# A change to a kernel

A Trainium2 kernel in Tile for eight cores. Each change is traced through the code before it is run; then its result is given, and at the end why.

## The inputs

From the reference program:

~~~python
kernel_name = 'mk_xattn_ffn_d1_seqx_r4_4ace4d'
~~~

The reference program's inputs, by name, type and shape, before any split over the cores:

~~~text
x: bfloat16 [32, 100, 256]
ctx_768: bfloat16 [32, 361, 192]
L0_xattn_ln1_g: bfloat16 [256]
L0_xattn_ln1_b: bfloat16 [256]
L0_xattn_ln2_g: bfloat16 [192]
L0_xattn_ln2_b: bfloat16 [192]
L0_xattn_Wq: bfloat16 [256, 256]
L0_xattn_bq: bfloat16 [256]
L0_xattn_Wk: bfloat16 [192, 256]
L0_xattn_bk: bfloat16 [256]
L0_xattn_Wv: bfloat16 [192, 256]
L0_xattn_bv: bfloat16 [256]
L0_xattn_Wo: bfloat16 [256, 256]
L0_xattn_bo: bfloat16 [256]
L0_ffn_ws1: bfloat16 [256, 256]
L0_ffn_bs1: bfloat16 [256]
L0_ffn_ws2: bfloat16 [256, 256]
L0_ffn_bs2: bfloat16 [256]
L0_ffn_We1: bfloat16 [31, 256, 256]
L0_ffn_Be1: bfloat16 [31, 256]
L0_ffn_We2: bfloat16 [31, 256, 256]
L0_ffn_Be2: bfloat16 [31, 256]
L0_ffn_Wr: bfloat16 [256, 31]
L0_ffn_br: bfloat16 [31]
~~~

## The kernel

This version passes the check below.

~~~python
import concourse.bass as bass
from concourse import mybir
from concourse.masks import make_identity
AF = mybir.ActivationFunctionType
OP = mybir.AluOpType
AX = mybir.AxisListType
BF = mybir.dt.bfloat16
F32 = mybir.dt.float32
NB = 4
TB = 100
NT = NB * TB
PARTS = [(0, 2), (2, 4)]
D = 256
DC = 192
S = 361
KP = (121, 120, 120)
KO = (240, 0, 120)
E = 31
EPS = 1e-5
SELN = 8
CORES = ("core_a", "core_b", "hbm")
ORDER = """
D D D D D D xs0 xs1 fwk xa0 xa1 cs02 wkT:A cs01 fwq D rx0 cs00 ca01 ca02 ca00 wqT:A sel cs10 pe cs12 rc0 A1 ce vf
xh1:V pc nb0 ca10 am1:A cq ch01:P ch02:V D A0 ch00:A ca12 cs11 pv xh0:V am0:A ca11 kv D D fx0 xs3 rc1 kvb fc0
cs31 xT0:A pk xa3 nb1 cs20 cT0:A ch12:P q01 ch11:V q00 kb:V qo01:A ch10:V fwv qo00:V xk1 fc1 wvT:A cs30 sc0
ca20 xk0 ca30 cT1:A cs22 pb xs2 xk2 nm0 fb sc1 bg0:A bT xk3 ca22 ex0 xa2 cs32 nm1 bg1:A rx1 D D ft0 rs0 ca32
ex1 ca31 pT0:V cs21 D D mi0 rc3 ca21 rs1 ft1 xh2:V uT0:A xh3:V pT1:A D po0 fx1 xn0 mi1 rc2 xT1:A nb3 ns0 uT1:A
D q10 ch30:V ch31:A q11 na0 ch32:V po1 qo10:A nb2 qo11:V ch21:P r20 D fc3 xn1 ch20:A xb0 ch22:A ns1 D fz0 re0
cT3:V zT0:A fc2 na1 sc3 r21 cT2:V xb1 D sc2 nm3 re1 fz1 nm2 zT1:A D lm0 ex2 f0_31 ex3 m80 rs2 ft2 ls0 f0_0 gt0
th0 pT2:V g0_31 ft3 rs3 rt0 mi2 f0_1 pT3:V gf0 uT2:V mi3 gT0:V po2 sp0 uT3:V G0_0 g0_0 xn2 po3 ns2 s0_31 g0_1
xn3 f0_2 h0_0 f0_3 g0_2 ns3 f0_4 h0_1 s0_0 g0_3 na2 f0_5 na3 sq00 g0_4 G0_2 s0_1 r22 h0_2 g0_5 f0_6 sq01 h0_3
s0_2 g0_6 xb2 f0_7 r23 G0_4 g0_7 fz2 s0_3 sq02 h0_4 zT2:A f0_8 xb3 s0_4 h0_5 re2 g0_8 fz3 f0_9 zT3:V re3 G0_6
g0_9 lm1 h0_6 s0_5 m81 h0_7 s0_6 f0_10 ls1 gt1 th1 h0_8 s0_7 rt1 g0_10 s0_8 f0_11 f0_12 g0_11 yb0 f0_13 h0_9
g0_12 h0_10 gf1 s0_9 gT1 h0_11 s0_10 sp1 g0_13 h0_12 s0_11 f0_14 h0_13 s0_12 g0_14 f0_15 s0_13 h0_14 g0_15
f0_16 s0_14 sq10 h0_15 g0_16 f0_17 s0_15 h0_16 g0_17 sq11 f0_18 s0_16 h0_17 g0_18 sq12 f0_19 s0_17 h0_18 g0_19
f0_20 s0_18 h0_19 g0_20 f0_21 s0_19 h0_20 g0_21 f0_22 s0_20 h0_21 g0_22 f0_23 s0_21 h0_22 g0_23 f0_24 s0_22
h0_23 g0_24 f0_25 s0_23 h0_24 g0_25 f0_26 s0_24 h0_25 g0_26 f0_27 s0_25 h0_26 g0_27 f0_28 s0_26 h0_27 g0_28
f0_29 s0_27 h0_28 g0_29 f0_30 f1_31 h0_29 g0_30 f1_0 s0_28 g1_31 h0_30 f1_1 g1_0 s0_29 f1_2 g1_1 h1_0 f1_3
s0_30 g1_2 h1_1 f1_4 yc00 ya00 h1_2 f1_5 g1_3 yc01 to00 ya01 ob00 f1_6 g1_4 h1_3 to01 s1_31 g1_5 ob01 f1_7 h1_4
s1_0 g1_6 h1_5 f1_8 g1_7 h1_6 f1_9 s1_1 g1_8 h1_7 f1_10 s1_2 g1_9 h1_8 f1_11 g1_10 h1_9 s1_3 f1_12 g1_11 h1_10
f1_13 s1_4 g1_12 h1_11 f1_14 g1_13 s1_5 h1_12 f1_15 g1_14 h1_13 f1_16 s1_6 g1_15 h1_14 f1_17 g1_16 s1_7 h1_15
f1_18 g1_17 h1_16 f1_19 s1_8 g1_18 h1_17 f1_20 s1_9 g1_19 h1_18 f1_21 g1_20 h1_19 f1_22 s1_10 g1_21 h1_20 f1_23
yb1 g1_22 h1_21 s1_11 f1_24 g1_23 h1_22 f1_25 s1_12 g1_24 h1_23 f1_26 g1_25 s1_13 h1_24 f1_27 g1_26 h1_25 s1_14
f1_28 g1_27 h1_26 s1_15 g1_28 f1_29 h1_27 s1_16 g1_29 h1_28 f1_30 s1_17 g1_30 h1_29 s1_18 s1_19 h1_30 s1_20
s1_21 s1_22 s1_23 s1_24 s1_25 s1_26 s1_27 s1_28 s1_29 s1_30 sb1_19 sb1_20 ya10 sb1_21 sb1_22 sb1_23 to10 sb1_24
sb1_25 ob10 sb1_26 sb1_27 sb1_28 sb1_29 sb1_30 sc1_19 sc1_20 sc1_21 ya11 sc1_22 sc1_23 sc1_24 sc1_25 yd1 sc1_26
to11 sc1_27 sc1_28 sc1_29 ob11 sc1_30 ya12 to12 ob12
"""
def input_shard_spec():
    return {"x": (CORES, None, None), "ctx_768": (CORES, None, None)}
def kernel(tc, ins, outs):
    nc = tc.nc
    out = outs[0][:]
    p = lambda n: ins["L0_" + n][:]
    from contextlib import ExitStack
    with ExitStack() as st:
        st.enter_context(nc.allow_low_precision("bf16 matmul operands"))
        st.enter_context(nc.allow_non_contiguous_dma("small vectors"))
        const = st.enter_context(tc.sbuf_pool(name="const", bufs=1))
        work = st.enter_context(tc.sbuf_pool(name="work", bufs=2))
        hpool = st.enter_context(tc.sbuf_pool(name="hpool", bufs=12))
        small = st.enter_context(tc.sbuf_pool(name="small", bufs=4))
        dram = st.enter_context(tc.tile_pool(name="dram", bufs=1, space=bass.MemoryType.DRAM))
        ps = st.enter_context(tc.psum_pool(name="ps", bufs=2))
        psh = st.enter_context(tc.psum_pool(name="psh", bufs=3))
        psy = st.enter_context(tc.psum_pool(name="psy", bufs=1))
        def late(shape, dt=F32):
            return ps.tile(shape, dt, name="pt", tag="pt")
        def early(shape, dt=F32):
            return psh.tile(shape, dt, name="H", tag="H")
        psg = st.enter_context(tc.psum_pool(name="psg", bufs=1))
        def side(shape, dt=F32, m=0):
            return psy.tile(shape, dt, name=f"Y{m}", tag=f"Y{m}") if m < 2 else psg.tile(shape, dt, name="Gp", tag="Gp")
        nc.scalar.preload_act_table_set("natural_log_exp_and_others")
        epsx = const.tile([128, 2], F32, name="epsx")
        nc.gpsimd.memset(epsx[:, 0:1], EPS * EPS)
        nc.gpsimd.memset(epsx[:, 1:2], EPS)
        mc = const.tile([128, NB, 3, 2], F32, name="mc")
        nc.gpsimd.memset(mc[:], 1.0)
        xt = const.tile([TB, NB, D], BF, name="xt")
        ct = const.tile([128, NB, 3, DC], BF, name="ct")
        wq = const.tile([128, 2, 256], BF, name="wq")
        wk = const.tile([96, 2, 256], BF, name="wk")
        wv = const.tile([96, 2, 256], BF, name="wv")
        wo = const.tile([128, 2, 256], BF, name="wo")
        x, ctx = ins["x"][:], ins["ctx_768"][:]
        VEC = {n: (i, q) for i, (n, q) in enumerate([("ln1_g", 128), ("ln2_g", 96), ("ln1_b", 128), ("bq", 128), ("bv", 128), ("ln2_b", 96)])}
        vb = const.tile([128, 6, 2], BF, name="vb")
        vf = const.tile([128, 6, 2], F32, name="vf")
        def load_vec(eng, n):
            i, q = VEC[n]
            eng.dma_start(out=vb[0:q, i], in_=p("xattn_" + n).rearrange("(p c) -> p c", c=2))
        def vec(n, c):
            i, q = VEC[n]
            return vf[0:q, i, c:c + 1]
        def ctx_load(b0, b1):
            nc.sync.dma_start(out=ct[0:120, b0:b1], in_=ctx[b0:b1, 0:360, :].rearrange("b (p k) d -> p b k d", k=3))
        nc.sync.dma_start(out=xt[:], in_=x.rearrange("b t d -> t b d"))
        nc.scalar.dma_start(out=wk[:], in_=p("xattn_Wk").rearrange("(p c) e -> p c e", c=2))
        nc.scalar.dma_start(out=wq[:], in_=p("xattn_Wq").rearrange("(p c) e -> p c e", c=2))
        ctx_load(0, 1)
        nc.sync.dma_start(out=ct[120:121, :, 0, :], in_=ctx[:, 360:361, :].rearrange("b p d -> p b d"))
        ctx_load(1, 2)
        zero = const.tile([128, 512], BF, name="zero")
        nc.vector.memset(zero[:], 0.0)
        nc.gpsimd.memset(vb[:], 0.0)
        load_vec(nc.gpsimd, "ln1_g")
        load_vec(nc.gpsimd, "ln2_g")
        load_vec(nc.gpsimd, "ln2_b")
        load_vec(nc.gpsimd, "bv")
        ident = const.tile([128, 128], BF, name="ident")
        make_identity(nc, ident[:])
        load_vec(nc.sync, "ln1_b")
        load_vec(nc.sync, "bq")
        nc.sync.dma_start(out=wv[:], in_=p("xattn_Wv").rearrange("(p c) e -> p c e", c=2))
        nc.sync.dma_start(out=wo[:], in_=p("xattn_Wo").rearrange("(p c) d -> p c d", c=2))
        ctx_load(2, 4)
        bo = const.tile([1, 256], BF, name="bo")
        nc.sync.dma_start(out=bo[:], in_=p("xattn_bo").rearrange("(o d) -> o d", o=1))
        wr = const.tile([128, 2, 31], BF, name="wr")
        be1 = const.tile([32, 256], BF, name="be1")
        be2 = const.tile([32, 256], BF, name="be2")
        brb = const.tile([1, 31], BF, name="brb")
        nc.sync.dma_start(out=be1[0:31, :], in_=p("ffn_Be1"))
        nc.sync.dma_start(out=be1[31:32, :], in_=p("ffn_bs1").rearrange("(o d) -> o d", o=1))
        nc.gpsimd.dma_start(out=wr[:], in_=p("ffn_Wr").rearrange("(p c) e -> p c e", c=2))
        nc.gpsimd.dma_start(out=brb[:], in_=p("ffn_br").rearrange("(o e) -> o e", o=1))
        nc.sync.dma_start(out=be2[0:31, :], in_=p("ffn_Be2"))
        gate = nc.sync.dma_start(out=be2[31:32, :], in_=p("ffn_bs2").rearrange("(o d) -> o d", o=1))
        w1 = const.tile([128, 32, 2, 256], BF, name="w1")
        w2 = const.tile([128, 32, 2, 256], BF, name="w2")
        loaded = [gate, gate, gate]
        def after(i, j, why):
            tc.add_manual_dep(i.ins, j.ins.name, mybir.DependencyInfo(mybir.DependencyClass.Sync, mybir.DependencyReason.DATA), reason=why)
        def load_w(out_, in_):
            i = nc.sync.dma_start(out=out_, in_=in_)
            after(i, loaded[-3], "few weight loads in flight")
            loaded.append(i)
        load_w(w1[:, 31], p("ffn_ws1").rearrange("(p c) f -> p c f", c=2))
        load_w(w2[:, 31], p("ffn_ws2").rearrange("(p c) f -> p c f", c=2))
        for e0 in range(0, 31, 3):
            e1 = min(31, e0 + 3)
            load_w(w1[:, e0:e1], p("ffn_We1")[e0:e1].rearrange("e (p c) f -> p e c f", c=2))
            load_w(w2[:, e0:e1], p("ffn_We2")[e0:e1].rearrange("e (p c) f -> p e c f", c=2))
        def rstd(out_ap, var_ap, n, parts, mul, col):
            t = small.tile([128, n], F32, name="lnv")
            nc.scalar.activation(t[0:parts], var_ap, AF.Ln, bias=epsx[0:parts, col:col + 1], scale=mul)
            nc.scalar.activation(out_ap, t[0:parts], AF.Exp, scale=-0.5)
        tks = [slice(b * TB, (b + 1) * TB) for b in range(NB)]
        tkp = [slice(0, 2 * TB), slice(2 * TB, 4 * TB)]
        xh = const.tile([TB, NB, D], BF, name="xh")
        mv = const.tile([TB, NB, 2], F32, name="mvx")
        rx = const.tile([TB, NB], F32, name="rx")
        xT = const.tile([128, 2, NT], BF, name="xT")
        qT = const.tile([96, 2, NB, 128], BF, name="qT")
        ch = const.tile([128, NB, 3, 256], BF, name="ch")
        cT = const.tile([96, NB, 2, 384], BF, name="cT")
        rc = const.tile([128, NB, 3], F32, name="rc")
        nb = const.tile([128, NB, 3], F32, name="nb")
        uT = const.tile([96, 2, NB, 128], BF, name="uT")
        rs = const.tile([TB, NB], F32, name="rs")
        mx = const.tile([TB, NB], F32, name="mx")
        nm = const.tile([TB, NB], F32, name="nm")
        vq = const.tile([96, 2], F32, name="vq")
        sm = const.tile([TB, NB], F32, name="sm")
        pr = const.tile([TB, NB, 384], BF, name="pr")
        pT = const.tile([128, NB, 3, TB], BF, name="pT")
        xk = const.tile([TB, NB, D], F32, name="xk")
        bg = const.tile([96, 2, 256], BF, name="bg")
        wkT = const.tile([128, 2, DC], BF, name="wkT")
        wqT = const.tile([128, 2, 256], BF, name="wqT")
        wvT = const.tile([128, 2, DC], BF, name="wvT")
        amat = const.tile([128, 2, 256], BF, name="amat")
        ce = const.tile([128, 2], BF, name="ce")
        cq = const.tile([96, 2], F32, name="cq")
        kv = const.tile([128, 2], F32, name="kv")
        kvb = const.tile([128, 2, TB], BF, name="kvb")
        kb = const.tile([TB, 256], F32, name="kb")
        ones = const.tile([1, 128], BF, name="ones")
        nc.gpsimd.memset(ones[:], 1.0)
        xn = const.tile([TB, NB, D], F32, name="xn")
        mv2 = const.tile([TB, NB, 2], F32, name="mv2")
        r2 = const.tile([TB, NB], F32, name="r2")
        vv = const.tile([TB, NB], F32, name="vv")
        mhalf = const.tile([128, 4], F32, name="mhalf")
        nc.gpsimd.memset(mhalf[:], -0.5)
        xb = const.tile([TB, NB, D], BF, name="xb")
        res = const.tile([TB, NB, D], F32, name="res")
        zT = const.tile([128, 2, 2, 256], BF, name="zT")
        lg = const.tile([TB, NB, E], F32, name="lg")
        ex = const.tile([TB, NB, E], F32, name="ex")
        gt = const.tile([TB, NB, E], F32, name="gt")
        m8 = const.tile([TB, NB, 8], F32, name="m8")
        se = const.tile([TB, NB], F32, name="se")
        gT = const.tile([32, NT], BF, name="gT")
        gb = const.tile([TB, NB, 32], BF, name="gb")
        nc.gpsimd.memset(gb[:, :, 31:32], 1.0)
        sel = const.tile([32, SELN, 128], BF, name="sel")
        be1T = const.tile([128, 2, 32], F32, name="be1T")
        gd = dram.tile([E, NT], BF, name="gd")
        GS = [const.tile([128, E, (b1 - b0) * TB], BF, name=f"G{i}") for i, (b0, b1) in enumerate(PARTS)]
        ys = const.tile([128, 4, 2, 128], BF, name="ys")
        for pad in (ch[:, :, :, DC:256], amat[:, :, DC:256], qT[:, :, :, TB:128], pr[:, :, S:384], uT[:, :, :, TB:128], zT[:, :, :, 2 * TB:256], ys[:, :, :, TB:128]):
            nc.vector.memset(pad, 0.0)
        step, bank = {}, {}
        PAIR = lambda g: (2 * g, 2 * g + 1)
        def on(name):
            def put(f):
                step[name] = f
                return f
            return put
        def cp(eng, out_, in_):
            (nc.scalar.copy if eng == "A" else nc.vector.tensor_copy)(out_, in_)
        def scaled(eng, out_, in_, scale, bias=None):
            if eng == "A":
                nc.scalar.activation(out_, in_, AF.Copy if bias is None else AF.Identity, bias=0.0 if bias is None else bias, scale=scale)
            elif bias is None:
                nc.vector.tensor_scalar_mul(out_, in_, scale)
            else:
                nc.vector.tensor_scalar(out=out_, in0=in_, scalar1=scale, scalar2=bias, op0=OP.mult, op1=OP.add)
        def normed(eng, out_, in_, mean, r, nbias=None):
            if eng == "A":
                nc.scalar.activation(out_, in_, AF.Identity, bias=nbias, scale=r)
            else:
                (nc.gpsimd if eng == "P" else nc.vector).tensor_scalar(out=out_, in0=in_, scalar1=mean, scalar2=r, op0=OP.subtract, op1=OP.mult)
        def pool_rstd(out_, var, n, parts, mul, add):
            t = small.tile([128, n], F32, name="pv")
            nc.gpsimd.tensor_scalar(out=t[0:parts], in0=var, scalar1=mul, scalar2=add, op0=OP.mult, op1=OP.add)
            nc.gpsimd.tensor_tensor(out=out_, in0=t[0:parts], in1=mhalf[0:parts, 0:n], op=OP.pow)
        def flip(w, rows, alloc):
            pt = alloc([128, 2, 2 * rows], BF)
            for c in range(2):
                for ec in range(2):
                    nc.tensor.transpose(pt[:, ec, c * rows:(c + 1) * rows], w[:, c, ec::2], ident[0:rows, 0:rows])
            return pt
        for n_, w_, r_, t_ in (("k", wk, 96, wkT), ("q", wq, 128, wqT), ("v", wv, 96, wvT)):
            @on("fw" + n_)
            def _(eng, n_=n_, w_=w_, r_=r_):
                bank["fw" + n_] = flip(w_, r_, side if n_ == "v" else early)
            @on(f"w{n_}T")
            def _(eng, n_=n_, t_=t_):
                cp(eng, t_[:], bank["fw" + n_][:])
        @on("vf")
        def _(eng):
            nc.vector.tensor_copy(vf[:, 0:2], vb[:, 0:2])
            nc.vector.tensor_scalar_mul(vq[:], vb[0:96, VEC["ln2_g"][0]], 1.0 / 16)
        for c_ in range(2):
            @on(f"A{c_}")
            def _(eng, c=c_):
                pa = bank[f"A{c}"] = side([128, 256], m=c)
                for ec in range(2):
                    nc.tensor.matmul(pa[:, 0:DC], lhsT=wqT[:, ec, c * 128:(c + 1) * 128], rhs=wkT[:, ec, :], start=ec == 0, stop=ec == 1)
            @on(f"am{c_}")
            def _(eng, c=c_):
                scaled(eng, amat[:, c, 0:DC], bank[f"A{c}"][:, 0:DC], vec("ln1_g", c))
        @on("pe")
        def _(eng):
            pe = bank["pe"] = side([128, 2], m=0)
            for ec in range(2):
                for c in range(2):
                    nc.tensor.matmul(pe[:, ec:ec + 1], lhsT=wq[:, c, ec::2], rhs=vb[:, VEC["ln1_b"][0], c:c + 1], start=c == 0, stop=c == 1)
        @on("ce")
        def _(eng):
            nc.vector.tensor_add(ce[:], bank["pe"][:], vb[:, VEC["bq"][0]])
        @on("pc")
        def _(eng):
            pc = bank["pc"] = side([96, 2], m=0)
            for m in range(2):
                for ec in range(2):
                    nc.tensor.matmul(pc[:, m:m + 1], lhsT=wkT[:, ec, m * 96:(m + 1) * 96], rhs=ce[:, ec:ec + 1], start=ec == 0, stop=ec == 1)
        @on("cq")
        def _(eng):
            nc.vector.tensor_mul(cq[:], bank["pc"][:], vq[:])
        @on("pb")
        def _(eng):
            pb = bank["pb"] = side([96, 2, 256], m=1)
            for m in range(2):
                for ec in range(2):
                    nc.tensor.matmul(pb[:, m], lhsT=wvT[:, ec, m * 96:(m + 1) * 96], rhs=wo[:, ec, :], start=ec == 0, stop=ec == 1)
        for m_ in range(2):
            @on(f"bg{m_}")
            def _(eng, m=m_):
                scaled(eng, bg[:, m], bank["pb"][:, m], vec("ln2_g", m))
        @on("pv")
        def _(eng):
            pv = bank["pv"] = side([128, 2], m=1)
            for ec in range(2):
                for m in range(2):
                    nc.tensor.matmul(pv[:, ec:ec + 1], lhsT=wv[:, m, ec::2], rhs=vb[0:96, VEC["ln2_b"][0], m:m + 1], start=m == 0, stop=m == 1)
        @on("kv")
        def _(eng):
            nc.vector.tensor_add(kv[:], bank["pv"][:], vb[:, VEC["bv"][0]])
        @on("kvb")
        def _(eng):
            nc.gpsimd.tensor_copy(kvb[:], kv[:].unsqueeze(2).to_broadcast([128, 2, TB]))
        @on("pk")
        def _(eng):
            pk = bank["pk"] = side([TB, 256], m=0)
            nc.tensor.matmul(pk[:], lhsT=ones[:, 0:TB], rhs=bo[:], start=True, stop=False)
            for ec in range(2):
                nc.tensor.matmul(pk[:], lhsT=kvb[:, ec], rhs=wo[:, ec], start=False, stop=ec == 1)
        @on("kb")
        def _(eng):
            cp(eng, kb[:], bank["pk"][:])
        @on("fb")
        def _(eng):
            pt = bank["fb"] = side([128, 2, 32], BF, m=0)
            for c in range(2):
                nc.tensor.transpose(pt[:, c], be1[:, c::2], ident[0:32, 0:32])
        @on("bT")
        def _(eng):
            nc.vector.tensor_copy(be1T[:], bank["fb"][:])
        for g_ in range(2):
            alloc_ = early if g_ == 0 else late
            @on(f"rx{g_}")
            def _(eng, g=g_):
                sl = slice(2 * g, 2 * g + 2)
                if g == 0:
                    rstd(rx[:, sl], mv[:, sl, 1], 2, TB, 1.0 + EPS, 0)
                else:
                    pool_rstd(rx[:, sl], mv[:, sl, 1], 2, TB, 1.0 + EPS, EPS * EPS)
            @on(f"fx{g_}")
            def _(eng, g=g_, alloc=alloc_):
                pt = bank[f"fx{g}"] = alloc([128, 2, 2 * TB], BF)
                for n, b in enumerate(PAIR(g)):
                    for c in range(2):
                        nc.tensor.transpose(pt[:, c, n * TB:(n + 1) * TB], xh[:, b, c::2], ident[0:TB, 0:TB])
            @on(f"xT{g_}")
            def _(eng, g=g_):
                cp(eng, xT[:, :, tkp[g]], bank[f"fx{g}"][:])
            for m_ in range(2):
                @on(f"q{g_}{m_}")
                def _(eng, g=g_, m=m_, alloc=alloc_):
                    pq = bank[f"q{g}{m}"] = alloc([128, 2 * TB])
                    for c in range(2):
                        nc.tensor.matmul(pq[:], lhsT=amat[:, c, m * 96:m * 96 + 128], rhs=xT[:, c, tkp[g]], start=c == 0, stop=c == 1)
                @on(f"qo{g_}{m_}")
                def _(eng, g=g_, m=m_):
                    scaled(eng, qT[:, m, 2 * g:2 * g + 2, 0:TB], bank[f"q{g}{m}"][0:96].rearrange("p (b t) -> p b t", b=2), vq[:, m:m + 1], cq[:, m:m + 1])
            alloc_r = (lambda sh, dt=F32: side(sh, dt, 0)) if g_ == 0 else late
            @on(f"lm{g_}")
            def _(eng, g=g_, alloc=alloc_r):
                pl = bank[f"lm{g}"] = alloc([128, 2, 32])
                for n, b in enumerate(PAIR(g)):
                    nc.tensor.matmul(pl[:, n, 0:E], lhsT=ones[:], rhs=brb[:], start=True, stop=False)
                    for c in range(2):
                        nc.tensor.matmul(pl[:, n, 0:E], lhsT=zT[:, c, g, n * TB:n * TB + 128], rhs=wr[:, c], start=False, stop=c == 1)
            @on(f"m8{g_}")
            def _(eng, g=g_):
                for n, b in enumerate(PAIR(g)):
                    nc.vector.max(out=m8[:, b], in_=bank[f"lm{g}"][0:TB, n, 0:E])
            @on(f"ls{g_}")
            def _(eng, g=g_):
                sl = slice(2 * g, 2 * g + 2)
                nc.vector.tensor_sub(ex[:, sl], bank[f"lm{g}"][0:TB, :, 0:E], m8[:, sl, 0:1].to_broadcast([TB, 2, E]))
            @on(f"gt{g_}")
            def _(eng, g=g_):
                sl = slice(2 * g, 2 * g + 2)
                nc.vector.tensor_tensor(out=gt[:, sl], in0=bank[f"lm{g}"][0:TB, :, 0:E], in1=m8[:, sl, 2:3].to_broadcast([TB, 2, E]), op=OP.is_ge)
            @on(f"th{g_}")
            def _(eng, g=g_):
                sl = slice(2 * g, 2 * g + 2)
                if g == 0:
                    nc.scalar.activation(ex[:, sl], ex[:, sl], AF.Exp)
                else:
                    nc.scalar.activation(ex[:, sl], ex[:, sl], AF.Tanh, scale=0.5)
            @on(f"rt{g_}")
            def _(eng, g=g_):
                sl = slice(2 * g, 2 * g + 2)
                if g == 1:
                    den = small.tile([TB, 2, E], F32, name="den")
                    nc.vector.tensor_scalar(out=den[:], in0=ex[:, sl], scalar1=-1.0, scalar2=1.0, op0=OP.mult, op1=OP.add)
                    nc.vector.reciprocal(den[:], den[:])
                    nc.vector.scalar_tensor_tensor(out=ex[:, sl], in0=ex[:, sl], scalar=1.0, in1=den[:], op0=OP.add, op1=OP.mult)
                nc.vector.reduce_sum(out=se[:, sl], in_=ex[:, sl], axis=AX.X)
                nc.vector.tensor_mul(gt[:, sl], gt[:, sl], ex[:, sl])
                nc.vector.reciprocal(se[:, sl], se[:, sl])
                nc.vector.tensor_mul(gb[:, sl, 0:E], gt[:, sl], se[:, sl].unsqueeze(2).to_broadcast([TB, 2, E]))
            @on(f"gf{g_}")
            def _(eng, g=g_, alloc=alloc_r):
                pt = bank[f"gf{g}"] = alloc([32, 2 * TB], BF)
                for n, b in enumerate(PAIR(g)):
                    nc.tensor.transpose(pt[:, n * TB:(n + 1) * TB], gb[:, b], ident[0:TB, 0:TB])
            @on(f"gT{g_}")
            def _(eng, g=g_):
                cp(eng, gT[:, tkp[g]], bank[f"gf{g}"][:])
            @on(f"sp{g_}")
            def _(eng, g=g_):
                nc.gpsimd.dma_start(out=gd[:, tkp[g]], in_=gT[0:E, tkp[g]])
            for k_, (e0_, e1_) in enumerate(((SELN if g_ == 0 else 0, 13), (13, 22), (22, 31))):
                @on(f"sq{g_}{k_}")
                def _(eng, g=g_, e0=e0_, e1=e1_):
                    nc.gpsimd.dma_start(out=GS[g][:, e0:e1], in_=gd[e0:e1, tkp[g]].rearrange("(o e) t -> o e t", o=1).to_broadcast([128, e1 - e0, 2 * TB]))
        for b_ in range(NB):
            alloc_ = early if b_ < 2 else late
            @on(f"xs{b_}")
            def _(eng, b=b_):
                bank[f"xs{b}"] = small.tile([TB, 6], F32, name="s6x", bufs=6)
                nc.vector.bn_stats(bank[f"xs{b}"][:], xt[:, b])
            @on(f"xa{b_}")
            def _(eng, b=b_):
                nc.vector.bn_aggr(mv[:, b], bank[f"xs{b}"][:])
            @on(f"xh{b_}")
            def _(eng, b=b_):
                normed(eng, xh[:, b], xt[:, b], mv[:, b, 0:1], rx[:, b:b + 1])
            for k_ in range(3):
                @on(f"cs{b_}{k_}")
                def _(eng, b=b_, k=k_):
                    bank[f"cs{b}{k}"] = small.tile([128, 6], F32, name="s6c", bufs=12)
                    nc.vector.bn_stats(bank[f"cs{b}{k}"][0:KP[k]], ct[0:KP[k], b, k])
                @on(f"ca{b_}{k_}")
                def _(eng, b=b_, k=k_):
                    nc.vector.bn_aggr(mc[0:KP[k], b, k], bank[f"cs{b}{k}"][0:KP[k]])
                @on(f"ch{b_}{k_}")
                def _(eng, b=b_, k=k_):
                    n = KP[k]
                    normed(eng, ch[0:n, b, k, 0:DC], ct[0:n, b, k], mc[0:n, b, k, 0:1], rc[0:n, b, k:k + 1], nb[0:n, b, k:k + 1])
            @on(f"rc{b_}")
            def _(eng, b=b_):
                if b < 2:
                    rstd(rc[0:121, b], mc[0:121, b, :, 1], 3, 121, 1.0, 1)
                else:
                    pool_rstd(rc[0:121, b], mc[0:121, b, :, 1], 3, 121, 1.0, EPS)
            @on(f"nb{b_}")
            def _(eng, b=b_):
                nc.vector.scalar_tensor_tensor(out=nb[0:121, b], in0=mc[0:121, b, :, 0], scalar=-1.0, in1=rc[0:121, b], op0=OP.mult, op1=OP.mult)
            @on(f"fc{b_}")
            def _(eng, b=b_, alloc=alloc_):
                pt = bank[f"fc{b}"] = alloc([128, 2, 384], BF)
                for k in range(3):
                    for m in range(2):
                        nc.tensor.transpose(pt[:, m, KO[k]:KO[k] + KP[k]], ch[0:KP[k], b, k, m::2], ident[0:KP[k], 0:KP[k]])
            @on(f"cT{b_}")
            def _(eng, b=b_):
                cp(eng, cT[:, b, :, 0:S], bank[f"fc{b}"][0:96, :, 0:S])
            @on(f"sc{b_}")
            def _(eng, b=b_, alloc=alloc_):
                sc = bank[f"sc{b}"] = alloc([128, S])
                for m in range(2):
                    nc.tensor.matmul(sc[:], lhsT=qT[:, m, b], rhs=cT[:, b, m, 0:S], start=m == 0, stop=m == 1)
            @on(f"nm{b_}")
            def _(eng, b=b_):
                nc.vector.reduce_max(out=nm[:, b:b + 1], in_=bank[f"sc{b}"][0:TB], axis=AX.X, negate=True)
            @on(f"ex{b_}")
            def _(eng, b=b_):
                nc.scalar.activation(pr[:, b, 0:S], bank[f"sc{b}"][0:TB], AF.Exp, bias=nm[:, b:b + 1], accum_out=sm[:, b:b + 1])
            @on(f"rs{b_}")
            def _(eng, b=b_):
                nc.vector.reciprocal(rs[:, b:b + 1], sm[:, b:b + 1])
            @on(f"ft{b_}")
            def _(eng, b=b_, alloc=alloc_):
                pt = bank[f"ft{b}"] = alloc([128, 3, TB], BF)
                for k in range(3):
                    nc.tensor.transpose(pt[:, k], pr[:, b, KO[k]:KO[k] + 128], ident[0:TB, 0:TB])
            @on(f"pT{b_}")
            def _(eng, b=b_):
                cp(eng, pT[0:121, b], bank[f"ft{b}"][0:121])
            @on(f"mi{b_}")
            def _(eng, b=b_, alloc=alloc_):
                pu = bank[f"mi{b}"] = alloc([128, 2, TB])
                for m in range(2):
                    for k in range(3):
                        nc.tensor.matmul(pu[:, m], lhsT=ch[0:KP[k], b, k, m::2], rhs=pT[0:KP[k], b, k], start=k == 0, stop=k == 2)
            @on(f"uT{b_}")
            def _(eng, b=b_):
                cp(eng, uT[:, :, b, 0:TB], bank[f"mi{b}"][0:96])
            @on(f"xk{b_}")
            def _(eng, b=b_):
                nc.gpsimd.tensor_add(xk[:, b], kb[:], xt[:, b])
            @on(f"po{b_}")
            def _(eng, b=b_, alloc=alloc_):
                po = bank[f"po{b}"] = alloc([128, 256])
                for m in range(2):
                    nc.tensor.matmul(po[:], lhsT=uT[:, m, b], rhs=bg[:, m], start=m == 0, stop=m == 1)
            @on(f"xn{b_}")
            def _(eng, b=b_):
                nc.vector.scalar_tensor_tensor(out=xn[:, b], in0=bank[f"po{b}"][0:TB], scalar=rs[:, b:b + 1], in1=xk[:, b], op0=OP.mult, op1=OP.add)
            @on(f"ns{b_}")
            def _(eng, b=b_):
                bank[f"ns{b}"] = small.tile([TB, 6], F32, name="s6x", bufs=6)
                nc.vector.bn_stats(bank[f"ns{b}"][:], xn[:, b])
            @on(f"na{b_}")
            def _(eng, b=b_):
                nc.vector.bn_aggr(mv2[:, b], bank[f"ns{b}"][:])
            @on(f"r2{b_}")
            def _(eng, b=b_):
                if b < 2:
                    rstd(r2[:, b:b + 1], mv2[:, b:b + 1, 1], 1, TB, 1.0, 1)
                else:
                    pool_rstd(r2[:, b:b + 1], mv2[:, b:b + 1, 1], 1, TB, 1.0, EPS)
            @on(f"xb{b_}")
            def _(eng, b=b_):
                normed("V", xb[:, b], xn[:, b], mv2[:, b, 0:1], r2[:, b:b + 1])
            @on(f"re{b_}")
            def _(eng, b=b_):
                nc.gpsimd.tensor_add(res[:, b], xn[:, b], xb[:, b])
            @on(f"fz{b_}")
            def _(eng, b=b_, alloc=alloc_):
                pt = bank[f"fz{b}"] = alloc([128, 2, TB], BF)
                for c in range(2):
                    nc.tensor.transpose(pt[:, c], xb[:, b, c::2], ident[0:TB, 0:TB])
            @on(f"zT{b_}")
            def _(eng, b=b_):
                cp(eng, zT[:, :, b // 2, (b % 2) * TB:(b % 2 + 1) * TB], bank[f"fz{b}"][:])
        @on("D")
        def _(eng):
            if "D" not in bank:
                bank["D"] = psg.tile([128, 512], F32, name="Gp", tag="Gp")
            nc.tensor.matmul(bank["D"][:], lhsT=zero[:, 0:128], rhs=zero[:], start=True, stop=True)
        @on("sel")
        def _(eng):
            nc.gpsimd.tensor_copy(sel[:], ident[0:32, 0:SELN].unsqueeze(2).to_broadcast([32, SELN, 128]))
        T = 2 * TB
        SPLIT = [[(0, T)], [(0, TB), (TB, TB + 64), (TB + 64, T), (TB, T)]]
        LATE = range(19, 31)
        ob = [const.tile([TB, 2, D], BF, name="ob0")] + [const.tile([TB, D], BF, name=f"ob{b}") for b in (2, 3)]
        def acc(i, m, n):
            if i == 0:
                return bank["Y0"][m][:]
            return bank["Y1"][1][:, m, 0:64] if n == 1 else bank["Y1"][n % 3 + n // 3][:, m]
        def second(i, e, parts):
            hb = bank[f"g{i}_{e}" if e == 31 else f"h{i}_{e}"]
            for j in range(2):
                for m in range(2):
                    for n in parts:
                        lo, hi = SPLIT[i][n]
                        nc.tensor.matmul(acc(i, m, n), lhsT=w2[:, e, j, m * 128:(m + 1) * 128], rhs=hb[:, j, lo:hi], start=j == 0 and (i == 0 or m == 0) and e == (31 if n != 2 else LATE[0]), stop=e == 30 and j == 1 and (i == 0 or m == 1))
        for i_ in range(2):
            for e_ in range(32):
                @on(f"f{i_}_{e_}")
                def _(eng, i=i_, e=e_):
                    H = bank[f"f{i}_{e}"] = early([128, 2, T])
                    for j in range(2):
                        for c in range(2):
                            nc.tensor.matmul(H[:, j], lhsT=w1[:, e, c, j::2], rhs=zT[:, c, i, 0:T], start=c == 0, stop=c == 1)
                @on(f"g{i_}_{e_}")
                def _(eng, i=i_, e=e_):
                    hb = bank[f"g{i}_{e}"] = hpool.tile([128, 2, T], BF, name="hb")
                    for j in range(2):
                        nc.scalar.activation(hb[:, j], bank[f"f{i}_{e}"][:, j], AF.Gelu, bias=be1T[:, j, e:e + 1])
                @on(f"G{i_}_{e_}")
                def _(eng, i=i_, e=e_):
                    g = psg.tile([128, 2, T], F32, name="Gp", tag="Gp")
                    for n in range(2):
                        bank[f"G{i}_{e + n}"] = g[:, n]
                        nc.tensor.matmul(g[:, n], lhsT=sel[:, e + n], rhs=gT[:, tkp[i]], start=True, stop=True)
                @on(f"h{i_}_{e_}")
                def _(eng, i=i_, e=e_):
                    g = bank[f"G{i}_{e}"] if i == 0 and e < SELN else GS[i][:, e]
                    hg = bank[f"h{i}_{e}"] = hpool.tile([128, 2, T], BF, name="hg", bufs=16)
                    nc.vector.tensor_mul(hg[:], bank[f"g{i}_{e}"][:], g.unsqueeze(1).to_broadcast([128, 2, T]))
                @on(f"s{i_}_{e_}")
                def _(eng, i=i_, e=e_):
                    if e == 31:
                        bank[f"Y{i}"] = [side([128, T], m=m) for m in range(2)] if i == 0 else [side([128, 2, TB], m=n) for n in range(2)]
                    second(i, e, (0,) if i == 0 or e in LATE else (0, 3))
                if i_ == 1 and e_ in LATE:
                    for n_ in (1, 2):
                        @on(f"s{'xbc'[n_]}1_{e_}")
                        def _(eng, e=e_, n=n_):
                            if e == LATE[0] and n == 2:
                                bank["Y1"].append(side([128, 2, TB - 64], m=2))
                            second(1, e, (n,))
            @on(f"yb{i_}")
            def _(eng, i=i_):
                for m in range(2):
                    for n in (0, 3)[:1 + i]:
                        lo, hi = SPLIT[i][n]
                        nc.tensor.matmul(acc(i, m, n), lhsT=be2[:, m * 128:(m + 1) * 128], rhs=gT[:, i * T + lo:i * T + hi], start=False, stop=False)
        for k_ in range(2):
            @on(f"ya0{k_}")
            def _(eng, k=k_):
                nc.scalar.copy(ys[:, k, 0, 0:TB], bank["Y0"][0][:, k * TB:(k + 1) * TB])
            @on(f"yc0{k_}")
            def _(eng, k=k_):
                nc.vector.tensor_copy(ys[:, k, 1, 0:TB], bank["Y0"][1][:, k * TB:(k + 1) * TB])
            @on(f"to0{k_}")
            def _(eng, k=k_):
                pt = bank[f"to0{k}"] = late([128, 256], BF)
                for m in range(2):
                    nc.tensor.transpose(pt[:, m * 128:(m + 1) * 128], ys[:, k, m], ident[:])
            @on(f"ob0{k_}")
            def _(eng, k=k_):
                nc.vector.tensor_add(ob[0][:, k], bank[f"to0{k}"][0:TB], res[:, k])
        yp = const.tile([128, 2, TB - 64], F32, name="yp")
        @on("yd1")
        def _(eng):
            nc.vector.tensor_copy(yp[:], bank["Y1"][1][:, :, 64:TB])
        for n_ in range(3):
            @on(f"ya1{n_}")
            def _(eng, n=n_):
                lo, hi = SPLIT[1][n]
                b = lo // TB
                y = ys[:, 2 + b, :, lo - b * TB:hi - b * TB]
                if n == 2:
                    nc.vector.tensor_add(y, bank["Y1"][2][:], yp[:])
                else:
                    nc.vector.tensor_copy(y, bank["Y1"][n][:, :, 0:hi - lo])
            @on(f"to1{n_}")
            def _(eng, n=n_):
                pt = bank[f"to1{n}"] = late([128, 256], BF)
                for m in range(2):
                    nc.tensor.transpose(pt[:, m * 128:(m + 1) * 128], ys[:, 2 + min(n, 1), m], ident[:])
            @on(f"ob1{n_}")
            def _(eng, n=n_):
                b = SPLIT[1][n][0] // TB
                t = slice(SPLIT[1][n][0] - b * TB, SPLIT[1][n][1] - b * TB)
                nc.vector.tensor_add(ob[1 + b][t], bank[f"to1{n}"][t], res[t, 2 + b])
        dst = out.rearrange("(r b) t d -> t r b d", b=NB)
        def share(parts):
            Rs = [const.tile([TB, 8, len(bs) * D], BF, name=f"R{bs[0]}_{lo}") for lo, hi, bs, eng, src in parts]
            with tc.collective(replica_groups=[list(range(8))], shared_outs=[R[p[0]:p[1]] for R, p in zip(Rs, parts)], sems=len(Rs)) as cc:
                incs = []
                for (lo, hi, bs, eng, src), R, sem in zip(parts, Rs, cc.sems):
                    incs.append(cc.remote_dma_broadcast_einops(R[lo:hi], src, remote_sem=sem, repeat="R p f -> S p R f"))
                for (lo, hi, *_), R, sem, inc in zip(parts, Rs, cc.sems, incs):
                    cc.wait_inc(sem, inc, acquire=[R[lo:hi]])
            for (lo, hi, bs, eng, src), R in zip(parts, Rs):
                got = R[:].rearrange("t r (b d) -> t r b d", d=D)
                cut = lo + (hi - lo) // 16 * 16
                for k, b in enumerate(bs):
                    eng.dma_start(out=dst[lo:cut, :, b], in_=got[lo:cut, :, k])
                    if cut < hi:
                        eng.dma_start(out=dst[cut:hi, :, b], in_=got[cut:hi, :, k])
        ET = mybir.EngineType
        with tc.manual_schedule(engines={ET.PE, ET.Activation, ET.DVE, ET.Pool}):
            done = set()
            for item in ORDER.split():
                name, _, eng = item.partition(":")
                step[name](eng)
                if name in ("ob00", "ob01") and {"ob00", "ob01"} <= done | {name}:
                    share([(0, TB, (0, 1), nc.sync, ob[0][:].rearrange("t b d -> t (b d)"))])
                done.add(name)
        share([(0, TB, (2,), nc.sync, ob[1][:]), (0, 64, (3,), nc.sync, ob[2][0:64]), (64, TB, (3,), nc.scalar, ob[2][64:TB])])
~~~

## The check

Each version is built for the chip and then run in the instruction-level simulator with its race detector on. The run must end, and the outputs must be finite and agree with the reference within bounds. A version can fail by a data race, a semaphore race, a deadlock, NaN or inf, wrong values, a read of memory that it has not written, or a refusal by the build. The simulator fills memory that was never written with NaN and refuses most reads of bytes that still belong to an earlier tile. Tile gives a tile its slot at its first write; tiles of one tag take their slots in the order in which the code first writes them, while other ready work may be reordered; a deadlock over slots is found when the kernel is built.

## Change 1, to the kernel above

~~~diff
--- before.py
+++ after.py
@@ -20,31 +20,32 @@
 SELN = 8
 CORES = ("core_a", "core_b", "hbm")
 ORDER = """
-D D D D D D xs0 xs1 fwk xa0 xa1 cs02 wkT:A cs01 fwq D rx0 cs00 ca01 ca02 ca00 wqT:A sel cs10 pe cs12 rc0 A1 ce vf
-xh1:V pc nb0 ca10 am1:A cq ch01:P ch02:V D A0 ch00:A ca12 cs11 pv xh0:V am0:A ca11 kv D D fx0 xs3 rc1 kvb fc0
-cs31 xT0:A pk xa3 nb1 cs20 cT0:A ch12:P q01 ch11:V q00 kb:V qo01:A ch10:V fwv qo00:V xk1 fc1 wvT:A cs30 sc0
-ca20 xk0 ca30 cT1:A cs22 pb xs2 xk2 nm0 fb sc1 bg0:A bT xk3 ca22 ex0 xa2 cs32 nm1 bg1:A rx1 D D ft0 rs0 ca32
-ex1 ca31 pT0:V cs21 D D mi0 rc3 ca21 rs1 ft1 xh2:V uT0:A xh3:V pT1:A D po0 fx1 xn0 mi1 rc2 xT1:A nb3 ns0 uT1:A
-D q10 ch30:V ch31:A q11 na0 ch32:V po1 qo10:A nb2 qo11:V ch21:P r20 D fc3 xn1 ch20:A xb0 ch22:A ns1 D fz0 re0
-cT3:V zT0:A fc2 na1 sc3 r21 cT2:V xb1 D sc2 nm3 re1 fz1 nm2 zT1:A D lm0 ex2 f0_31 ex3 m80 rs2 ft2 ls0 f0_0 gt0
-th0 pT2:V g0_31 ft3 rs3 rt0 mi2 f0_1 pT3:V gf0 uT2:V mi3 gT0:V po2 sp0 uT3:V G0_0 g0_0 xn2 po3 ns2 s0_31 g0_1
-xn3 f0_2 h0_0 f0_3 g0_2 ns3 f0_4 h0_1 s0_0 g0_3 na2 f0_5 na3 sq00 g0_4 G0_2 s0_1 r22 h0_2 g0_5 f0_6 sq01 h0_3
-s0_2 g0_6 xb2 f0_7 r23 G0_4 g0_7 fz2 s0_3 sq02 h0_4 zT2:A f0_8 xb3 s0_4 h0_5 re2 g0_8 fz3 f0_9 zT3:V re3 G0_6
-g0_9 lm1 h0_6 s0_5 m81 h0_7 s0_6 f0_10 ls1 gt1 th1 h0_8 s0_7 rt1 g0_10 s0_8 f0_11 f0_12 g0_11 yb0 f0_13 h0_9
-g0_12 h0_10 gf1 s0_9 gT1 h0_11 s0_10 sp1 g0_13 h0_12 s0_11 f0_14 h0_13 s0_12 g0_14 f0_15 s0_13 h0_14 g0_15
-f0_16 s0_14 sq10 h0_15 g0_16 f0_17 s0_15 h0_16 g0_17 sq11 f0_18 s0_16 h0_17 g0_18 sq12 f0_19 s0_17 h0_18 g0_19
-f0_20 s0_18 h0_19 g0_20 f0_21 s0_19 h0_20 g0_21 f0_22 s0_20 h0_21 g0_22 f0_23 s0_21 h0_22 g0_23 f0_24 s0_22
-h0_23 g0_24 f0_25 s0_23 h0_24 g0_25 f0_26 s0_24 h0_25 g0_26 f0_27 s0_25 h0_26 g0_27 f0_28 s0_26 h0_27 g0_28
-f0_29 s0_27 h0_28 g0_29 f0_30 f1_31 h0_29 g0_30 f1_0 s0_28 g1_31 h0_30 f1_1 g1_0 s0_29 f1_2 g1_1 h1_0 f1_3
-s0_30 g1_2 h1_1 f1_4 yc00 ya00 h1_2 f1_5 g1_3 yc01 to00 ya01 ob00 f1_6 g1_4 h1_3 to01 s1_31 g1_5 ob01 f1_7 h1_4
-s1_0 g1_6 h1_5 f1_8 g1_7 h1_6 f1_9 s1_1 g1_8 h1_7 f1_10 s1_2 g1_9 h1_8 f1_11 g1_10 h1_9 s1_3 f1_12 g1_11 h1_10
-f1_13 s1_4 g1_12 h1_11 f1_14 g1_13 s1_5 h1_12 f1_15 g1_14 h1_13 f1_16 s1_6 g1_15 h1_14 f1_17 g1_16 s1_7 h1_15
-f1_18 g1_17 h1_16 f1_19 s1_8 g1_18 h1_17 f1_20 s1_9 g1_19 h1_18 f1_21 g1_20 h1_19 f1_22 s1_10 g1_21 h1_20 f1_23
-yb1 g1_22 h1_21 s1_11 f1_24 g1_23 h1_22 f1_25 s1_12 g1_24 h1_23 f1_26 g1_25 s1_13 h1_24 f1_27 g1_26 h1_25 s1_14
-f1_28 g1_27 h1_26 s1_15 g1_28 f1_29 h1_27 s1_16 g1_29 h1_28 f1_30 s1_17 g1_30 h1_29 s1_18 s1_19 h1_30 s1_20
-s1_21 s1_22 s1_23 s1_24 s1_25 s1_26 s1_27 s1_28 s1_29 s1_30 sb1_19 sb1_20 ya10 sb1_21 sb1_22 sb1_23 to10 sb1_24
-sb1_25 ob10 sb1_26 sb1_27 sb1_28 sb1_29 sb1_30 sc1_19 sc1_20 sc1_21 ya11 sc1_22 sc1_23 sc1_24 sc1_25 yd1 sc1_26
-to11 sc1_27 sc1_28 sc1_29 ob11 sc1_30 ya12 to12 ob12
+D D D D D D xs1 xs0 fwk xa1 xa0 cs02 wkT:A cs01 fwq D rx0 cs00 ca01 ca00 ca02 wqT:A sel cs10 pe cs12 rc0 A1 vf ce
+ca12 xh1:V pc am1:A nb0 cq ch01:V ch00:P D A0 ch02:A cs11 pv ca10 ca11 am0:A xh0:V kv rc1 xs3 D D fx0 kvb fc0
+cs31 xT0:A pk nb1 xa3 ch12:V ch11:P ch10:A q01 cT0:V q00 kb:A qo01:V qo00:A xk1 D fwv cs30 fc1 cs22 wvT:A sc0
+ca30 xk0 cs32 cT1:A xs2 pb nm0 xk2 fb sc1 bg0:A ca32 bT xk3 xa2 ca31 ex0 nm1 rc3 bg1:V ex1 D D ft0 rs0 pT0:V D
+ft1 rs1 mi0 ca22 pT1:A rx1 nb3 cs20 uT0:A D mi1 ch30:V ch31:A po0 ch32:V uT1:A ca20 xh3:V xn0 fc3 po1 ns0 cT3:A
+xn1 na0 xh2:V ns1 r20 na1 r21 xb0 D D D D D D D fz0 xb1 re0 fx1 zT0:A cs21 fz1 re1 xT1:A zT1:V D lm0 q11 ca21
+m80 q10 rc2 qo11:A f0_31 ls0 gt0 qo10:V th0 f0_0 g0_31 rt0 sc3 f0_1 nb2 nm3 gf0 ch21:P gT0:V ch20:V G0_0 et3
+sp0 s0_31 ch22:V g0_0 f0_2 ex3 fc2 g0_1 f0_3 yb0 cT2:V g0_2 ft3 f0_4 rs3 pT3:V sc2 h0_0 g0_3 mi3 nm2 f0_5 sq00
+uT3:A h0_1 s0_0 g0_4 po3 sq01 G0_2 et2 xn3 s0_1 g0_5 h0_2 f0_6 sq02 ns3 s0_2 ex2 g0_6 f0_7 f0_8 g0_7 f0_9 na3
+rs2 h0_3 r23 ft2 g0_8 f0_10 pT2:V G0_4 xb3 g0_9 mi2 re3 h0_4 fz3 s0_3 uT2:A zT3:A h0_5 f0_11 g0_10 po2 G0_6
+g0_11 xn2 s0_4 h0_6 s0_5 ns2 s0_6 h0_7 f0_12 na2 h0_8 s0_7 r22 g0_12 h0_9 s0_8 h0_10 s0_9 xb2 h0_11 s0_10 re2
+h0_12 fz2 f0_13 zT2:A s0_11 g0_13 lm1 f0_14 m81 h0_13 s0_12 g0_14 ls1 gt1 f0_15 s0_13 th1 h0_14 g0_15 rt1 f0_16
+s0_14 g0_16 f0_17 h0_15 f0_18 g0_17 h0_16 gf1 s0_15 gT1 g0_18 s0_16 h0_17 sp1 f0_19 h0_18 s0_17 g0_19 f0_20
+s0_18 h0_19 g0_20 f0_21 s0_19 h0_20 g0_21 f0_22 sq10 s0_20 h0_21 g0_22 f0_23 sq11 s0_21 h0_22 g0_23 f0_24 sq12
+s0_22 h0_23 g0_24 f0_25 s0_23 h0_24 g0_25 f0_26 s0_24 h0_25 g0_26 f0_27 s0_25 h0_26 g0_27 f0_28 s0_26 h0_27
+g0_28 f0_29 s0_27 h0_28 g0_29 f0_30 f1_31 h0_29 g0_30 f1_0 s0_28 g1_31 h0_30 f1_1 g1_0 s0_29 f1_2 g1_1 h1_0
+f1_3 s0_30 g1_2 h1_1 f1_4 yc00 ya00 h1_2 f1_5 g1_3 yc01 to00 ya01 ob00 f1_6 g1_4 h1_3 to01 s1_31 g1_5 ob01 f1_7
+h1_4 s1_0 g1_6 h1_5 f1_8 g1_7 h1_6 f1_9 s1_1 g1_8 h1_7 f1_10 s1_2 g1_9 h1_8 f1_11 g1_10 h1_9 s1_3 f1_12 g1_11
+h1_10 f1_13 s1_4 g1_12 h1_11 f1_14 g1_13 s1_5 h1_12 f1_15 g1_14 h1_13 f1_16 s1_6 g1_15 h1_14 f1_17 g1_16 s1_7
+h1_15 f1_18 g1_17 h1_16 f1_19 s1_8 g1_18 h1_17 f1_20 s1_9 g1_19 h1_18 f1_21 g1_20 h1_19 f1_22 s1_10 g1_21 h1_20
+f1_23 yb1 g1_22 h1_21 s1_11 f1_24 g1_23 h1_22 f1_25 s1_12 g1_24 h1_23 f1_26 g1_25 s1_13 h1_24 f1_27 s1_14 g1_26
+h1_25 f1_28 s1_15 g1_27 h1_26 f1_29 s1_16 g1_28 s1_17 h1_27 f1_30 s1_18 g1_29 h1_28 s1_19 s1_20 s1_21 g1_30
+s1_22 h1_29 s1_23 s1_24 s1_25 h1_30 s1_26 s1_27 s1_28 s1_29 s1_30 sb1_13 sb1_14 ya10 sb1_15 sb1_16 sb1_17 to10
+sb1_18 sb1_19 ob10 sb1_20 sb1_21 sb1_22 sb1_23 sb1_24 sb1_25 sb1_26 sb1_27 sb1_28 sb1_29 sb1_30 sc1_13 sc1_14
+sc1_15 ya11 sc1_16 sc1_17 sc1_18 sc1_19 yd1 sc1_20 to11 sc1_21 sc1_22 sc1_23 ob11 sc1_24 sc1_25 sc1_26 sc1_27
+sc1_28 sc1_29 sc1_30 ya12 to12 ob12
 """
 def input_shard_spec():
     return {"x": (CORES, None, None), "ctx_768": (CORES, None, None)}
@@ -164,6 +165,8 @@
         vq = const.tile([96, 2], F32, name="vq")
         sm = const.tile([TB, NB], F32, name="sm")
         pr = const.tile([TB, NB, 384], BF, name="pr")
+        th = const.tile([TB, 2, S], F32, name="th")
+        td = const.tile([TB, S], F32, name="td")
         pT = const.tile([128, NB, 3, TB], BF, name="pT")
         xk = const.tile([TB, NB, D], F32, name="xk")
         bg = const.tile([96, 2, 256], BF, name="bg")
@@ -198,7 +201,8 @@
         sel = const.tile([32, SELN, 128], BF, name="sel")
         be1T = const.tile([128, 2, 32], F32, name="be1T")
         gd = dram.tile([E, NT], BF, name="gd")
-        GS = [const.tile([128, E, (b1 - b0) * TB], BF, name=f"G{i}") for i, (b0, b1) in enumerate(PARTS)]
+        GO = (SELN, 0)
+        GS = [const.tile([128, E - o, 2 * TB], BF, name=f"G{i}") for i, o in enumerate(GO)]
         ys = const.tile([128, 4, 2, 128], BF, name="ys")
         for pad in (ch[:, :, :, DC:256], amat[:, :, DC:256], qT[:, :, :, TB:128], pr[:, :, S:384], uT[:, :, :, TB:128], zT[:, :, :, 2 * TB:256], ys[:, :, :, TB:128]):
             nc.vector.memset(pad, 0.0)
@@ -390,7 +394,7 @@
             for k_, (e0_, e1_) in enumerate(((SELN if g_ == 0 else 0, 13), (13, 22), (22, 31))):
                 @on(f"sq{g_}{k_}")
                 def _(eng, g=g_, e0=e0_, e1=e1_):
-                    nc.gpsimd.dma_start(out=GS[g][:, e0:e1], in_=gd[e0:e1, tkp[g]].rearrange("(o e) t -> o e t", o=1).to_broadcast([128, e1 - e0, 2 * TB]))
+                    nc.gpsimd.dma_start(out=GS[g][:, e0 - GO[g]:e1 - GO[g]], in_=gd[e0:e1, tkp[g]].rearrange("(o e) t -> o e t", o=1).to_broadcast([128, e1 - e0, 2 * TB]))
         for b_ in range(NB):
             alloc_ = early if b_ < 2 else late
             @on(f"xs{b_}")
@@ -441,9 +445,20 @@
             @on(f"nm{b_}")
             def _(eng, b=b_):
                 nc.vector.reduce_max(out=nm[:, b:b + 1], in_=bank[f"sc{b}"][0:TB], axis=AX.X, negate=True)
+                if b >= 2:
+                    nc.vector.tensor_scalar_mul(nm[:, b:b + 1], nm[:, b:b + 1], 0.5)
+            @on(f"et{b_}")
+            def _(eng, b=b_):
+                nc.scalar.activation(th[:, b - 2], bank[f"sc{b}"][0:TB], AF.Tanh, bias=nm[:, b:b + 1], scale=0.5)
             @on(f"ex{b_}")
             def _(eng, b=b_):
-                nc.scalar.activation(pr[:, b, 0:S], bank[f"sc{b}"][0:TB], AF.Exp, bias=nm[:, b:b + 1], accum_out=sm[:, b:b + 1])
+                if b < 2:
+                    nc.scalar.activation(pr[:, b, 0:S], bank[f"sc{b}"][0:TB], AF.Exp, bias=nm[:, b:b + 1], accum_out=sm[:, b:b + 1])
+                    return
+                t = th[:, b - 2]
+                nc.vector.tensor_scalar(out=td[:], in0=t, scalar1=-1.0, scalar2=1.0, op0=OP.mult, op1=OP.add)
+                nc.vector.reciprocal(td[:], td[:])
+                nc.vector.scalar_tensor_tensor(out=pr[:, b, 0:S], in0=t, scalar=1.0, in1=td[:], op0=OP.add, op1=OP.mult, accum_out=sm[:, b:b + 1])
             @on(f"rs{b_}")
             def _(eng, b=b_):
                 nc.vector.reciprocal(rs[:, b:b + 1], sm[:, b:b + 1])
@@ -512,7 +527,7 @@
             nc.gpsimd.tensor_copy(sel[:], ident[0:32, 0:SELN].unsqueeze(2).to_broadcast([32, SELN, 128]))
         T = 2 * TB
         SPLIT = [[(0, T)], [(0, TB), (TB, TB + 64), (TB + 64, T), (TB, T)]]
-        LATE = range(19, 31)
+        LATE = range(13, 31)
         ob = [const.tile([TB, 2, D], BF, name="ob0")] + [const.tile([TB, D], BF, name=f"ob{b}") for b in (2, 3)]
         def acc(i, m, n):
             if i == 0:
@@ -546,8 +561,8 @@
                         nc.tensor.matmul(g[:, n], lhsT=sel[:, e + n], rhs=gT[:, tkp[i]], start=True, stop=True)
                 @on(f"h{i_}_{e_}")
                 def _(eng, i=i_, e=e_):
-                    g = bank[f"G{i}_{e}"] if i == 0 and e < SELN else GS[i][:, e]
-                    hg = bank[f"h{i}_{e}"] = hpool.tile([128, 2, T], BF, name="hg", bufs=16)
+                    g = bank[f"G{i}_{e}"] if i == 0 and e < SELN else GS[i][:, e - GO[i]]
+                    hg = bank[f"h{i}_{e}"] = hpool.tile([128, 2, T], BF, name="hg", bufs=22)
                     nc.vector.tensor_mul(hg[:], bank[f"g{i}_{e}"][:], g.unsqueeze(1).to_broadcast([128, 2, T]))
                 @on(f"s{i_}_{e_}")
                 def _(eng, i=i_, e=e_):
~~~

### Trace

1. Hunks in order.
 - `ORDER`: steps permuted. `et2` and `et3` are new, `yb0` and `sq1*` move, and `sb1_*`/`sc1_*` start at 13. Tags touched: `H` (3 slots), `pt` (2), `Y0`, `Y1`, `Gp` (1 each).
 - `th` [100,2,361] F32 and `td` [100,361] F32 are added to `const`.
 - `GS` is resized: G0 holds 23 experts, G1 holds 31, with offset `GO`.
 - `sq` writes `GS[g][:, e0 - GO[g]:e1 - GO[g]]`.
 - `nm`, `et`, `ex` for b>=2: exp is replaced by tanh plus a DVE quotient.
 - `LATE` becomes 13..30.
 - `h` reads `GS[i][:, e - GO[i]]`; `hg` goes from 16 to 22 buffers.

2. Space, in bytes per partition, each tile rounded up to 32.
 - Early constants `epsx` to `brb`: 13984. `w1` and `w2`: 65536, total 79520.
 - `xh` through `sm`: 20384, total 99904.
 - `pr` 3072, `th` 2912, `td` 1472, `pT` 2400, `xk` 4096: total 113856.
 - `bg` through `be1T`: 23872, total 137728.
 - G0 is 23*400=9200, rounded to 9216; G1 is 12416: total 159360.
 - `ys` 2048, `ob` 2048, `yp` 288: total 163744.
 - `R` tiles 8192+3*4096=20480: total 184224.
 - `hb` 12*800=9600, `hg` 22*800=17600: total 211424.
 - `small` (`s6x` 192, `s6c` 384, `lnv` 128, `pv` 128, `den` 1024): 1856, total 213280.
 The Trainium skill's SBUF page gives about 208 KiB usable, 212992 bytes. The rounded sum is 288 over. Two corrections apply: unrounded, the sum is about 212466; and `lg`, `mx`, `vv` (576 rounded) are never written, so under slot-at-first-write they need no slot, giving 212704. Both land under, by under 600 bytes. Without the G0 cut of 3200 the total would exceed the limit on every count. This stays open as a narrow margin.

3. `GS` indices. `sq00` writes experts 8..12 at 0:5, `sq01` 13..21 at 5:14, `sq02` 22..30 at 14:23, exactly 23. `h0_8` reads index 0 and `h0_30` reads 22. `h0_0..7` take `bank[f"G{i}_{e}"]`, so no negative index is formed. G1 has offset 0 and is filled by `sq10..12`, all before `h1_0`. Closed.

4. `H` slots, checked as if they rotated: each allocation then needs the tile three earlier read.
 - Order: fwk, fwq, fx0, fc0, q01, q00, fc1, sc0, sc1, ft0, ft1, mi0, mi1, po0, po1, fz0, fz1, f0_31, f0_0, and so on.
 - `q00` needs fx0, read by `xT0:A` earlier. `fc1` needs fc0, `cT0:V` earlier. `sc0` needs q01, `qo01:V` earlier. `ft1` needs sc0, with `nm0` and `ex0` earlier. `mi0` needs sc1, `ex1` earlier. `fz1` needs po0, `xn0` earlier.
 - `f0_1` needs fz1, `zT1:V` earlier. `f0_9` needs f0_6, `g0_6` earlier. `f1_30` needs f1_27, `g1_27` earlier.
 All readers precede.

5. `pt` slots, checked as if they rotated: each allocation then needs the tile two earlier.
 - Order: fc3, fx1, q11, q10, sc3, fc2, ft3, sc2, mi3, po3, ft2, mi2, fz3, po2, fz2, lm1, gf1, to00, and so on.
 - `sc3` needs q11 (`qo11:A` before), `ft3` needs sc3 (`nm3`, `et3` before), `sc2` needs fc2 (`cT2:V` before), `mi3` needs ft3 (`pT3:V` before).
 - On that count `po3` needs sc2, whose readers are `nm2` and `et2`, and the text has `g0_4 po3 sq01 G0_2 et2`. Is this a cycle? PE would then stop at `po3` until ACT runs `et2`. ACT's items before `et2` are `uT3:A` and `g0_4`, reading mi3 and f0_4, both ahead of `po3` on PE. `nm2` on DVE also precedes and needs only sc2. Nothing `et2` needs lies behind `po3`, so even then PE would only wait.
 - By the same count `ft2` needs mi3 (`uT3:A`), `mi2` needs po3 (`xn3`), `fz3` needs ft2 (`pT2:V`), `po2` needs mi2 (`uT2:A`), `fz2` needs fz3 (`zT3:A`), `lm1` needs po2 (`xn2`), `gf1` needs fz2 (`zT2:A`), all before.
 No cycle.

6. Single-slot banks.
 - `Y0`: pe/`ce`, pc/`cq`, A0/`am0`, pk/`kb`, fb/`bT`, lm0/`m80 ls0 gt0`, gf0/`gT0`, then `s0_31`, then `s1_31` after `ya00 ya01`.
 - `Y1`: A1/`am1`, pv/`kv`, fwv/`wvT`, pb/`bg0 bg1`, then `s0_31`; `yc01` precedes `s1_31`.
 - `Gp`: the last `D` precedes `lm0`, hence `G0_0`. `G0_2` follows `h0_1`, `G0_4` follows `h0_3`, `G0_6` follows `h0_5`, and `sc1_13` comes long after `h0_7`.
 Closed.

7. `hg`: h1_13..h1_30 are 18 tiles held until their `sc1_e`. `h1_30` reuses the slot of h1_8, whose reader `s1_8` is early; `h1_22` reuses h1_0's. No held tile is needed back. `hb`: g1_31's slot returns no earlier than g1_11, and `s1_31` comes before `g1_5`.

8. `LATE`. `s1_12` uses parts (0,3); `s1_13` uses (0,); `sb1_13..30` add columns 0:64 of `Y1[1]`; `sc1_13..30` fill `Y1[2]`. All 18 names appear twice over. `start` for n==2 fires at e==13, j==0, m==0, and m==1 then meets clear bits: the PSUM page says `first_mm` clears the whole bank and a later matmul overwrites where the bit is clear. `yb1` adds bias on parts 0 and 3 after `s1_31`. `yd1` saves columns 64:100, holding experts 31 and 0..12 plus bias, and `ya12` adds the rest. `ya10` follows `s1_30`, `ya11` follows `sb1_30`, `ya12` follows `sc1_30`. `yb0` now comes after `s0_31` and `gT0`, with start and stop False. Sums are complete.

9. New softmax. `nm` becomes -max/2 and `th` = tanh(s/2 - max/2) <= 0. (1+t)/(1-t) equals exp(s-max); the denominator lies in [1,2], so no division by zero. Near t=-1 the loss is about 1e-7 absolute, harmless beside a maximum term of 1. `ex3` and `ex2` share `td`, both on DVE, with Tile ordering the reuse. `et` reads PSUM on ACT with a [100,1] bias; the DVE operations read SBUF at partition 0 only. `accum_out` on `scalar_tensor_tensor` must sum: the ScalarE pages describe accumulation for ACTIVATE, but the Trainium skill does not say how this DVE form reduces. `sm` is F32 and its readers `rs3`, `rs2` follow.

10. Other moved readers. `rc1` follows ca12, ca10, ca11; `rc2` follows ca22, ca20, ca21; `rc3` follows ca30, ca32, ca31. `rx1` follows `xa3`, `xa2`; `fx1` follows `xh3`, `xh2`; `ch31:A` follows `nb3`; `ch02:A` follows `nb0`; `ch10:A` follows `nb1`. `s6c` has 12 tiles for 12 slots. Every read has its producer.

11. Weighing. No ordering or value fault follows. What remains is the space margin of step 2 (a build refusal) and the accumulator form of step 9. The riskiest new access, on step 5's count, would be `po3` taking sc2's slot ahead of `et2`, closed by `uT3:A` and `g0_4` being ACT's only nearby predecessors. The forecast is a pass, with refusal by the build as the first alternative.

Verdict before the run: it passes the check (chance of passing: 75 in 100).

### Result

The version was refused by the build.

~~~text
ValueError: Not enough space for pool "small" with 1.8125 kb per partition, max_allocated=0 in MemoryType.SB. There was 1.375 kb per partition left
Pool allocated at kernel.py:75
~~~

## Trying a fix

Step 2 found this fault and left it open: its 1856 bytes for `small` are the message's 1.8125 kb, against 1.375 kb, 1408 bytes, left. A repair must supply 448 bytes. `den`, allocated once in `rt1`, holds four slots of 256; one slot frees 768 and keeps the change whole.

~~~diff
--- before.py
+++ after.py
@@ -373,5 +373,5 @@
                 sl = slice(2 * g, 2 * g + 2)
                 if g == 1:
-                    den = small.tile([TB, 2, E], F32, name="den")
+                    den = small.tile([TB, 2, E], F32, name="den", bufs=1)
                     nc.vector.tensor_scalar(out=den[:], in0=ex[:, sl], scalar1=-1.0, scalar2=1.0, op0=OP.mult, op1=OP.add)
                     nc.vector.reciprocal(den[:], den[:])
~~~

`small` falls to 1088 bytes, 320 below the 1408 left. Only `rt1` allocates `den`, and only once, so one slot adds no wait and no deadlock. The refusal may have hidden a fault in the new quotient, chiefly in the sum through `accum_out`, or a later need for space. The reordered slots were recounted without a cycle, so a pass is the likelier outcome. Chance of passing: 84 in 100.

The patched version passed the check.

The run confirms that 1088 bytes for `small` fit and that nothing else in the version fails the check; the patched version was not run on a chip. The patch cures the fault and gives up no overlap, since `den` is allocated once, in `rt1`, and keeps every part of the change. By the same count 320 bytes stay free. One `hb` or `hg` slot fewer, 800 bytes, is another place to save.

## Why change 1 failed

The rule that decides is that a pool is placed whole, with every slot of every tag at its padded size, used or not. The padding is Tile's; that the pool must fit whole is what the message shows. Before the change the same count comes to 5984 bytes less, net of the smaller G0, and that room protected these lines.

On a chip. The build refuses this version, so no program exists and nothing reaches a chip.

The trace in hindsight. Step 2 had the answer and let it go. It formed the padded total, 213280, found it 288 over, and then wrote "Two corrections apply". Neither was supported.

The first dropped the padding that the step had itself laid down, and which Tile applies to SBUF tiles. The second gave `lg`, `mx` and `vv` no space because slots come at first write; that rule concerns when a tile gets its slot, and nothing printed shrinks a pool's size by it.

The additions of step 2 recount correctly. With 1408 bytes left, they imply 212832 usable, 160 below the limit taken from the skill's approximate figure. The printed lines do not explain the 160, and the padded total exceeds either limit. Step 11 still ranked the overflow below a pass.

Step 9 left open whether `accum_out` sums; the patched version has the same lines and passes, so that was no fault in the simulator. Step 6 put `fwv` in `Y1`; `flip` calls `side` with its default `m=0`, so `fwv` takes `Y0`. Its conclusion survives, because `kb:A` precedes `fwv` and `wvT:A` precedes `fb` in `ORDER`.

To carry over. When a change adds tiles and raises `bufs` in a nearly full SBUF, add every pool's slots in padded bytes, and let a padded total above the limit decide. Do not win back a few hundred bytes by dropping padding or unwritten tiles.
